# Semaphores for the initial fills in a software-pipelined embedding, attention and top-1 expert tower

A Trainium2 kernel in raw Bass, reviewed for correctness before it was run.

## The reference

~~~python
import numpy as np
import jax
import jax.numpy as jnp
def _softmax(x, axis=-1):
    return jax.nn.softmax(x, axis=axis)
def _gelu(x):
    return jax.nn.gelu(x, approximate=True)
def _silu(x):
    return jax.nn.silu(x)
def _sigmoid(x):
    return jax.nn.sigmoid(x)
def _layernorm(x, axis=-1, eps=1e-05):
    m = jnp.mean(x, axis=axis, keepdims=True)
    v = jnp.var(x, axis=axis, keepdims=True)
    return (x - m) / jnp.sqrt(v + eps)
def _scatter_add(tgt, idx, src, axis=0):
    return tgt.at[idx].add(src)
def _segment_sum(src, seg, n):
    return jax.ops.segment_sum(src, seg, n)
kernel_name = 'mk_lm_tower_d1_tok_ids1024_r4_fee1c9'
def setup_inputs(seed: int=0):
    np.random.seed(seed)
    _w = jnp.asarray
    def _rec_inputs():
        import jax
        import jax.numpy as jnp
        _rk = jax.random.key(seed)
        x = jax.random.randint(jax.random.fold_in(_rk, 1), (8, 256), 0, 31993, jnp.int32)
        return x
    x = _rec_inputs()
    def _L0_tok_setup():
        import jax, jax.numpy as jnp
        import numpy as np
        VOCAB_SIZE = 8000
        EMBED_DIM = 256
        def _trunc_normal(key, shape, lo=-3.0, hi=3.0):
            return jax.random.truncated_normal(key, lo, hi, shape, dtype=jnp.float32)
        key = jax.random.key(seed)
        k_x, k_w = jax.random.split(key)
        x = jax.random.randint(k_x, (4, 512), 0, VOCAB_SIZE, dtype=jnp.int64 if jax.config.read('jax_enable_x64') else jnp.int32)
        embeddings = _trunc_normal(k_w, (VOCAB_SIZE, EMBED_DIM))
        return {'x': x, 'embeddings': embeddings}
    _L0_tok_all = _L0_tok_setup()
    _L0_tok_in = {k: v for k, v in _L0_tok_all.items() if k in ('embeddings',)}
    del _L0_tok_all
    def _L0_attn_setup():
        import jax, jax.numpy as jnp
        import numpy as np
        N_HEADS = 16
        def _rotate_half(t):
            shp = t.shape
            t2 = t.reshape(*shp[:-1], shp[-1] // 2, 2)
            return jnp.stack((-t2[..., 1], t2[..., 0]), axis=-1).reshape(shp)
        key = jax.random.key(seed)
        k1, k2, k3 = jax.random.split(key, 3)
        B, N, D = (2, 512, 256)
        x = jax.random.normal(k1, (B, N, D), dtype=jnp.float32)
        w_qkv = jax.random.normal(k2, (D, 3 * D), dtype=jnp.float32) * D ** (-0.5)
        w_proj = jax.random.normal(k3, (D, D), dtype=jnp.float32) * D ** (-0.5)
        return {'x': x, 'w_qkv': w_qkv, 'w_proj': w_proj}
    _L0_attn_all = _L0_attn_setup()
    _L0_attn_in = {k: v for k, v in _L0_attn_all.items() if k in ('w_qkv', 'w_proj')}
    del _L0_attn_all
    def _L0_ffn_setup():
        import jax, jax.numpy as jnp
        import numpy as np
        B, S, H, E = (2, 2048, 256, 8)
        SCALE = 0.5
        key = jax.random.key(seed)
        k1, k2 = jax.random.split(key)
        x = jax.random.normal(k1, (B, S, H), dtype=jnp.float32)
        gate_w = jax.random.normal(k2, (E, H), dtype=jnp.float32) * 0.02
        coeff = SCALE * (1.0 + 0.05 * jnp.arange(E, dtype=jnp.float32))
        expert_w = coeff[:, None, None] * jnp.eye(H, dtype=jnp.float32)
        return {'x': x, 'gate_w': gate_w, 'expert_w': expert_w}
    _L0_ffn_all = _L0_ffn_setup()
    _L0_ffn_in = {k: v for k, v in _L0_ffn_all.items() if k in ('gate_w', 'expert_w')}
    del _L0_ffn_all
    return {'x': x, 'L0_tok_embeddings': _L0_tok_in['embeddings'], 'L0_attn_w_qkv': _L0_attn_in['w_qkv'], 'L0_attn_w_proj': _L0_attn_in['w_proj'], 'L0_ffn_gate_w': _L0_ffn_in['gate_w'], 'L0_ffn_expert_w': _L0_ffn_in['expert_w']}
def reference(x, L0_tok_embeddings, L0_attn_w_qkv, L0_attn_w_proj, L0_ffn_gate_w, L0_ffn_expert_w):
    import jax
    import jax.numpy as jnp
    def _L0_tok_ref(x, embeddings):
        import jax, jax.numpy as jnp
        import numpy as np
        VOCAB_SIZE = 8000
        EMBED_DIM = 256
        def _trunc_normal(key, shape, lo=-3.0, hi=3.0):
            return jax.random.truncated_normal(key, lo, hi, shape, dtype=jnp.float32)
        vocab_size = embeddings.shape[0]
        onehot = (x[..., None] == jnp.arange(vocab_size)).astype(embeddings.dtype)
        return jnp.einsum('...v,vd->...d', onehot, embeddings)
    def _L0_attn_ref(x, w_qkv, w_proj):
        import jax, jax.numpy as jnp
        import numpy as np
        N_HEADS = 16
        def _rotate_half(t):
            shp = t.shape
            t2 = t.reshape(*shp[:-1], shp[-1] // 2, 2)
            return jnp.stack((-t2[..., 1], t2[..., 0]), axis=-1).reshape(shp)
        B, N, D = x.shape
        H = N_HEADS
        hd = D // H
        qkv = x @ w_qkv
        qkv = qkv.reshape(B, N, 3, H, hd).transpose(2, 0, 3, 1, 4)
        q, k, v = (qkv[0], qkv[1], qkv[2])
        inv_freq = 1.0 / 10000.0 ** (jnp.arange(0, hd, 2, dtype=jnp.float32) / hd)
        freqs = jnp.arange(N, dtype=jnp.float32)[:, None] * inv_freq[None, :]
        sin = jnp.repeat(jnp.sin(freqs), 2, axis=-1)[None, None]
        cos = jnp.repeat(jnp.cos(freqs), 2, axis=-1)[None, None]
        q = q * cos + _rotate_half(q) * sin
        k = k * cos + _rotate_half(k) * sin
        scale = hd ** (-0.5)
        attn = jax.nn.softmax(jnp.einsum('bhqd,bhkd->bhqk', q, k) * scale, axis=-1)
        out = jnp.einsum('bhqk,bhkd->bhqd', attn, v)
        out = out.transpose(0, 2, 1, 3).reshape(B, N, D)
        return out @ w_proj
    def _L0_ffn_ref(x, gate_w, expert_w):
        import jax, jax.numpy as jnp
        import numpy as np
        B, S, H, E = (2, 2048, 256, 8)
        SCALE = 0.5
        scores = jnp.einsum('bsh,eh->bse', x, gate_w)
        chosen = jnp.argmax(scores, axis=-1)
        onehot = jax.nn.one_hot(chosen, gate_w.shape[0], dtype=x.dtype)
        expert_out = jnp.einsum('bsh,efh->bsef', x, expert_w)
        return x + jnp.einsum('bsef,bse->bsf', expert_out, onehot)
    h = _L0_tok_ref(x, L0_tok_embeddings)
    h = h + _L0_attn_ref(_layernorm(h, axis=-1), L0_attn_w_qkv, L0_attn_w_proj)
    h = h + _L0_ffn_ref(_layernorm(h, axis=-1), L0_ffn_gate_w, L0_ffn_expert_w)
    return h
_drawn_inputs = setup_inputs
def setup_inputs(seed=0):
    import zlib
    import numpy as np
    out = dict(_drawn_inputs(seed))
    spreads = {}
    factors = {}
    for name, (base, spread) in spreads.items():
        noise = np.random.default_rng([zlib.crc32(name.encode()), seed]).standard_normal(out[name].shape)
        drawn = base * np.exp(spread * noise) if base else spread * noise
        out[name] = jnp.asarray(drawn.astype(out[name].dtype))
    for name, factor in factors.items():
        out[name] = (out[name] * factor).astype(out[name].dtype)
    return out
~~~

## The kernel before

This version failed with a semaphore race:

~~~text
SemaphoreRace: DVE (I-2406) increments semaphore 116:filled from 2 to 3 and is not ordered after Pool (I-150)'s wait for it >= 2, which can be met by Pool (I-145) (incremented it to 1), Pool (I-146) (incremented it to 2) and also by Pool (I-145) (incremented it to 1) and this update: on hardware the wait may pass after either.
~~~

~~~python
from contextlib import ExitStack
import numpy as np
import concourse.bass as bass
from concourse import mybir
F32 = mybir.dt.float32
F32R = mybir.dt.float32r
I32 = mybir.dt.int32
U32 = mybir.dt.uint32
ALU = mybir.AluOpType
ACT = mybir.ActivationFunctionType
AX = mybir.AxisListType
P = 128
EPS = 1e-5
RING = 8
STRIP = 32
PARTS = 4
N_EXP = 8
def rope_tables(n, hd):
    inv = (1.0 / np.float32(10000.0) ** (np.arange(0, hd, 2, dtype=np.float32) / np.float32(hd))).astype(np.float32)
    angle = np.arange(n, dtype=np.float32)[:, None] * inv[None, :]
    cos = np.repeat(np.cos(angle), 2, axis=-1)
    sin = np.repeat(np.sin(angle), 2, axis=-1)
    sin[:, 0::2] *= -1
    both = np.stack([cos, sin], axis=1).astype(np.float32)
    return np.ascontiguousarray(both.reshape(n // P, P, 2, hd).transpose(1, 0, 2, 3))
def tower(nc, x, emb, w_qkv, w_proj, gate_w, expert_w, rope, ramp, out):
    NB, N, _ = out.shape
    V, D = emb.shape
    HD = rope.shape[3]
    NH = D // HD
    NT = N // P
    C = D // P
    PAIRS = NH // 2
    GROUPS = NH // 4
    HALF = PAIRS // 2
    SCALE = float(HD) ** -0.5
    KS = 3 * HD
    KM = KS + 2
    assert NT == 2 and C == 2 and NH == 16 and HD == 16 and NB % 2 == 0
    with ExitStack() as ctx:
        def sb(name, shape, dt=F32):
            return ctx.enter_context(nc.sbuf_tensor(name, shape, dt))
        def bank(name):
            return ctx.enter_context(nc.psum_tensor(name, [P, 512], F32))
        def sem(name):
            return ctx.enter_context(nc.semaphore(name))
        rope_sb = sb("rope_sb", [P, NT, 2, HD])
        ramp_sb = sb("ramp_sb", [P, N_EXP])
        ident = sb("ident", [P, P])
        ident_r = sb("ident_r", [P, P], F32R)
        neg_half = sb("neg_half", [P, NT])
        wqkv_h = sb("wqkv_h", [P, C, 3 * D], F32R)
        wqkv_l = sb("wqkv_l", [P, C, 3 * D], F32R)
        wp_h = sb("wp_h", [P, C, D], F32R)
        wp_l = sb("wp_l", [P, C, D], F32R)
        ew_raw = sb("ew_raw", [P, C, N_EXP * D])
        ew_h = sb("ew_h", [P, C, N_EXP * D], F32R)
        ew_l = sb("ew_l", [P, C, N_EXP * D], F32R)
        gw_raw = sb("gw_raw", [P, C, N_EXP])
        gw_h = sb("gw_h", [P, C, N_EXP], F32R)
        gw_l = sb("gw_l", [P, C, N_EXP], F32R)
        ids = sb("ids", [P, NB * NT], I32)
        h0 = sb("h0", [P, NB * NT, D])
        f_st = sb("f_st", [P, NT, 6])
        f_mv = sb("f_mv", [P, NT, 2])
        f_ve = sb("f_ve", [P, NT])
        f_rs = sb("f_rs", [P, NT])
        xn = sb("xn", [P, NT, D])
        x_h = sb("x_h", [P, C, NT, P], F32R)
        x_l = sb("x_l", [P, C, NT, P], F32R)
        rope_a = sb("rope_a", [P, NT, 2 * NH, HD])
        rope_b = sb("rope_b", [P, NT, 2 * NH, HD])
        qk = sb("qk", [P, NT, 2 * NH, HD])
        parts = sb("parts", [P, NT, 2 * NH, PARTS, HD], F32R)
        q_stack = [sb(f"q_stack{i}", [P, PAIRS, N], F32R) for i in range(2)]
        k_stack = [sb(f"k_stack{i}", [P, PAIRS, N], F32R) for i in range(2)]
        vals = [sb(f"vals{i}", [P, NT, NH, STRIP]) for i in range(2)]
        neg_max = sb("neg_max", [P, 2, NT, 2, HALF])
        max_parts = sb("max_parts", [P, 2, NT, 2, 2, HALF], F32R)
        max_rows = sb("max_rows", [4 * HALF, 2, N], F32R)
        probs = sb("probs", [P, RING, NT, N])
        wqkv_raw = probs[:, 0:3, :, :].rearrange("p r t n -> p (r t n)").rearrange("p (c n) -> p c n", c=C)
        wp_raw = probs[:, 3, :, :]
        o_t = sb("o_t", [P, GROUPS, N])
        o_rs = sb("o_rs", [P, NT, NH])
        o_n = sb("o_n", [P, NT, NH, HD])
        o_h = sb("o_h", [P, C, NT, P], F32R)
        o_l = sb("o_l", [P, C, NT, P], F32R)
        h1 = sb("h1", [P, NT, D])
        g_st = sb("g_st", [P, NT, 6])
        g_mv = sb("g_mv", [P, NT, 2])
        g_ve = sb("g_ve", [P, NT])
        g_rs = sb("g_rs", [P, NT])
        yn = sb("yn", [P, NT, D])
        y_h = sb("y_h", [P, C, NT, P], F32R)
        y_l = sb("y_l", [P, C, NT, P], F32R)
        base = sb("base", [P, NT, D])
        score = sb("score", [P, NT, N_EXP])
        top = sb("top", [P, NT, 8])
        top_at = sb("top_at", [P, NT, 8], U32)
        mask = sb("mask", [P, NT, N_EXP])
        acc = sb("acc", [P, 2, NT, D])
        res = sb("res", [P, NT, D])
        s_bank = [bank("s_bank0"), bank("s_bank1")]
        f_bank = bank("f_bank")
        t_bank = [bank("t_bank0"), bank("t_bank1")]
        o_bank = bank("o_bank")
        m_bank = [bank("m_bank0"), bank("m_bank1")]
        ids_in, rope_in, wqkv_in, wp_in, ew_in, gw_in = map(sem, "ids_in rope_in wqkv_in wp_in ew_in gw_in".split())
        gathered = [sem(f"gathered{b}") for b in range(NB)]
        h_in = sem("h_in")
        h_zero, filled, ident_ok, identr_ok = map(sem, "h_zero filled ident_ok identr_ok".split())
        wqkv_h_ok, wqkv_l_ok, wp_h_ok, wp_l_ok = map(sem, "wqkv_h_ok wqkv_l_ok wp_h_ok wp_l_ok".split())
        ew_h_ok, ew_l_ok, gw_h_ok, gw_l_ok = map(sem, "ew_h_ok ew_l_ok gw_h_ok gw_l_ok".split())
        f_stats, f_moments, f_var, f_rstd, f_normed = map(sem, "f_stats f_moments f_var f_rstd f_normed".split())
        xt_ps, xh_ok, xl_ok, v_ps, v_ok, qk_ps = map(sem, "xt_ps xh_ok xl_ok v_ps v_ok qk_ps".split())
        roped, rotated, part_h, part_d, part_l = map(sem, "roped rotated part_h part_d part_l".split())
        stack_ps, stack_ok = map(sem, "stack_ps stack_ok".split())
        s_ps, max_ok, mh_ok, ml_ok, mt_ps, mt_ok = map(sem, "s_ps max_ok mh_ok ml_ok mt_ps mt_ok".split())
        m_in = [sem("m_in0"), sem("m_in1")]
        t_ps, exp_ok, o_ps, o_ok = map(sem, "t_ps exp_ok o_ps o_ok".split())
        ot_ps, ors_ok, on_ok, ont_ps, oh_ok, ol_ok, proj_ps, h1_ok = map(
            sem, "ot_ps ors_ok on_ok ont_ps oh_ok ol_ok proj_ps h1_ok".split())
        g_stats, g_moments, g_var, g_rstd, g_normed, base_ok = map(
            sem, "g_stats g_moments g_var g_rstd g_normed base_ok".split())
        yt_ps, yh_ok, yl_ok, gate_ps, score_ok, top_ok, at_ok, mask_ok = map(
            sem, "yt_ps yh_ok yl_ok gate_ps score_ok top_ok at_ok mask_ok".split())
        exp_ps, acc_ok, res_ok, out_ok = map(sem, "expert_ps acc_ok res_ok out_ok".split())
        def steps(engine, step, post):
            step(0, True, False)
            with engine.Fori(0, (NB - 2) // 2) as i:
                step(i * 2 + 1, True, True, 1)
                step(i * 2 + 2, True, True, 0)
            step(NB - 1, False, True)
            post(NB - 1)
        def wait(engine, semaphore, value):
            if not isinstance(value, int) or value > 0:
                engine.wait_ge(semaphore, value)
        def wait_apart(engine, semaphore, value):
            if not isinstance(value, int):
                value = engine.snap(engine.to_reg(value))
            engine.wait_ge(ident_ok, 1)
            wait(engine, semaphore, value)
        block = ctx.enter_context(nc.Block())
        @block.sync
        def _(sp):
            sp.dma_start(ids[:, :], x).then_inc(ids_in, 16)
            sp.dma_start(wqkv_raw, w_qkv.rearrange("(c p) n -> p c n", p=P)).then_inc(wqkv_in, 16)
            sp.dma_start(rope_sb[:, :, :, :], rope).then_inc(rope_in, 16)
            sp.dma_start(ramp_sb[:, :], ramp).then_inc(rope_in, 16)
            sp.dma_start(wp_raw, w_proj.rearrange("(c p) n -> p c n", p=P)).then_inc(wp_in, 16)
            sp.dma_start(gw_raw[:, :, :], gate_w).then_inc(gw_in, 16)
            sp.dma_start(ew_raw[:, :, :], expert_w).then_inc(ew_in, 16)
            def landed(b):
                sp.wait_ge(gathered[b], 16 * NT)
                sp.sem_inc(h_in, 1)
            def maximum(b, p):
                for u in range(2):
                    wait(sp, mt_ok, b * 2 + u + 1)
                    for par in range(2):
                        r = 64 * par + KS
                        sp.dma_start(q_stack[p][r:r + 2, HALF * u:HALF * u + HALF, :].bitcast(F32),
                                     max_rows[2 * HALF * par:2 * HALF * (par + 1), u, :].bitcast(F32)).then_inc(m_in[u], 16)
            def post(b):
                wait(sp, res_ok, b + 1)
                sp.dma_start(out[b].rearrange("(t p) d -> p t d", p=P), res[:, :, :]).then_inc(out_ok, 16)
            def step(b, front, last, p=None):
                p = b % 2 if p is None else p
                if front:
                    maximum(b + 1, 1 - p)
                if last:
                    post(b - 1)
            landed(0)
            landed(1)
            maximum(0, 0)
            for b in range(2, NB):
                landed(b)
            steps(sp, step, post)
            sp.wait_ge(out_ok, 16 * NB)
        @block.gpsimd
        def _(pool):
            g = nc.gpsimd
            g.memset(ident[:, :], 0.0).then_inc(filled, 1)
            g.memset(neg_half[:, :], -0.5).then_inc(filled, 1)
            pool.wait_ge(filled, 2)
            g.affine_select(out=ident[:, :], in_=ident[:, :], compare_op=ALU.not_equal, fill=1.0, base=0,
                            pattern=[[-1, P]], channel_multiplier=1).then_inc(ident_ok, 1)
            pool.wait_ge(ids_in, 16)
            for j in range(NB * NT):
                pool.wait_ge(h_zero, j // NT + 1)
                g.indirect_dma_start(h0[:, j, :], None, emb, bass.IndirectOffsetOnAxis(ap=ids[:, j:j + 1], axis=0),
                                     bounds_check=V - 1, oob_is_err=False).then_inc(gathered[j // NT], 16)
            def front(b):
                wait_apart(pool, f_moments, b * NT + NT)
                g.tensor_scalar(f_ve[:, :], f_mv[:, :, 1], EPS, None, ALU.add).then_inc(f_var, 1)
                wait(pool, f_var, b + 1)
                g.tensor_tensor(f_rs[:, :], f_ve[:, :], neg_half[:, :], ALU.pow).then_inc(f_rstd, 1)
                for t in range(NT):
                    wait_apart(pool, rotated, b * NT + t + 1)
                    g.tensor_copy(parts[:, t, 0:NH, 2, :], qk[:, t, 0:NH, :]).then_inc(part_d, 1)
                    g.tensor_copy(parts[:, t, NH:2 * NH, 1, :], qk[:, t, NH:2 * NH, :]).then_inc(part_d, 1)
            def post(b):
                wait_apart(pool, g_moments, b * NT + NT)
                g.tensor_scalar(g_ve[:, :], g_mv[:, :, 1], EPS, None, ALU.add).then_inc(g_var, 1)
                wait(pool, g_var, b + 1)
                g.tensor_tensor(g_rs[:, :], g_ve[:, :], neg_half[:, :], ALU.pow).then_inc(g_rstd, 1)
                wait(pool, g_normed, b * NT + NT)
                g.tensor_tensor(base[:, :, :], h1[:, :, :], yn[:, :, :], ALU.add).then_inc(base_ok, 1)
            def finish(b):
                wait(pool, acc_ok, b * 16 + 16)
                wait(pool, out_ok, b * 16)
                g.tensor_tensor(res[:, :, :], acc[:, 0, :, :], acc[:, 1, :, :], ALU.add).then_inc(res_ok, 1)
            def expert_weights():
                pool.wait_ge(gw_h_ok, 1)
                g.tensor_tensor(gw_l[:, :, :], gw_raw[:, :, :], gw_h[:, :, :].bitcast(F32), ALU.subtract).then_inc(gw_l_ok, 1)
                for k in range(8):
                    pool.wait_ge(ew_h_ok, k + 1)
                    w = slice(k % 4 * 2 * D, (k % 4 + 1) * 2 * D)
                    g.tensor_tensor(ew_l[:, k // 4, w], ew_raw[:, k // 4, w], ew_h[:, k // 4, w].bitcast(F32),
                                    ALU.subtract).then_inc(ew_l_ok, 1)
            def step(b, f, last, p=None):
                if f:
                    front(b + 1)
                if not last:
                    expert_weights()
                if last:
                    post(b - 1)
                    finish(b - 1)
            def tail(b):
                post(b)
                finish(b)
            front(0)
            steps(pool, step, tail)
        @block.tensor
        def _(pe):
            mm = nc.tensor.matmul
            tr = nc.tensor.transpose
            def product(o, xh, xl, wh, wl):
                n = 0
                for c in range(C):
                    for a, w in ((xh, wh), (xl, wh), (xh, wl)):
                        m = mm(o, a(c), w(c), start=(n == 0), stop=(n == 3 * C - 1))
                        n += 1
                return m
            def x_transpose(b):
                wait(pe, mt_ok, b * 2)
                wait(pe, f_normed, b * NT + NT)
                for c in range(C):
                    for t in range(NT):
                        k = (c * NT + t) * P
                        m = tr(f_bank[:, k:k + P], xn[:, t, c * P:(c + 1) * P], ident[:, :])
                m.then_inc(xt_ps, 1)
            def project(b):
                wait(pe, xl_ok, b + 1)
                for t in range(NT):
                    m = product(f_bank[:, t * D:(t + 1) * D], lambda c: x_h[:, c, t, :], lambda c: x_l[:, c, t, :],
                                lambda c: wqkv_h[:, c, 2 * D:3 * D], lambda c: wqkv_l[:, c, 2 * D:3 * D])
                m.then_inc(v_ps, 1)
                wait(pe, max_ok, b * NH)
                for t in range(NT):
                    product(s_bank[t][:, :], lambda c: x_h[:, c, t, :], lambda c: x_l[:, c, t, :],
                            lambda c: wqkv_h[:, c, 0:2 * D], lambda c: wqkv_l[:, c, 0:2 * D]).then_inc(qk_ps, 1)
            def stack(b, k):
                t, kind, half = k // 4, k % 4 // 2, k % 2
                if k % 4 == 0:
                    wait(pe, part_h, b * NT + t + 1)
                    wait(pe, part_d, b * 2 * NT + 2 * t + 2)
                    wait(pe, part_l, b * 2 * NT + 2 * t + 2)
                if k < 2:
                    wait(pe, roped, b * 2 * NT + 2 * NT)
                else:
                    wait(pe, stack_ok, b * 8 + k - 1)
                for j in range(HALF):
                    h = kind * NH + 2 * (half * HALF + j)
                    m = tr(s_bank[k % 2][:, j * P:(j + 1) * P].bitcast(F32R),
                           parts[:, t, h:h + 2, :, :].rearrange("p h a d -> p (h a d)"), ident_r[:, :])
                m.then_inc(stack_ps, 1)
            def scores(b, p, h):
                if h == 0:
                    wait(pe, stack_ok, b * 8 + 8)
                if h >= 2:
                    wait(pe, max_ok, b * NH + h - 1)
                r = 64 * (h % 2)
                for t in range(NT):
                    m = mm(s_bank[h % 2][:, t * N:(t + 1) * N], q_stack[p][r:r + KS, h // 2, t * P:(t + 1) * P],
                           k_stack[p][r:r + KS, h // 2, :], start=True, stop=True)
                m.then_inc(s_ps, 1)
            def max_transpose(b, u):
                if u == 0:
                    wait(pe, v_ok, b + 1)
                wait(pe, mt_ok, b * 2 + u)
                wait(pe, ml_ok, b * 2 + u + 1)
                for t in range(NT):
                    m = tr(f_bank[0:4 * HALF, t * P:(t + 1) * P].bitcast(F32R),
                           max_parts[:, u, t, :, :, :].rearrange("p a b c -> p (a b c)"), ident_r[:, :])
                m.then_inc(mt_ps, 1)
            def t_scores(b, p, h):
                if h % 8 == 0:
                    wait(pe, m_in[h // 8], b * 32 + 32)
                wait(pe, exp_ok, b * NH + h - 1)
                r = 64 * (h % 2)
                for c in range(NT):
                    m = mm(t_bank[h % 2][:, c * N:(c + 1) * N], k_stack[p][r:r + KM, h // 2, c * P:(c + 1) * P],
                           q_stack[p][r:r + KM, h // 2, :], start=True, stop=True)
                m.then_inc(t_ps, 1)
            def outputs(b, p, g):
                wait(pe, exp_ok, b * NH + 4 * g + 4)
                wait(pe, o_ok, b * GROUPS + g)
                for c in range(NT):
                    for j in range(4):
                        m = mm(o_bank[STRIP * j:STRIP * (j + 1), 0:N], vals[p][:, c, 4 * g + j, :],
                               probs[:, (4 * g + j) % RING, c, :], start=(c == 0), stop=(c == NT - 1),
                               skip_group_check=True)
                m.then_inc(o_ps, 1)
            def o_transpose(b):
                wait(pe, o_ok, b * GROUPS + GROUPS)
                wait(pe, acc_ok, b * 16)
                for t in range(NT):
                    for g in range(GROUPS):
                        m = tr(m_bank[t][:, g * P:(g + 1) * P], o_t[:, g, t * P:(t + 1) * P], ident[:, :])
                    m.then_inc(ot_ps, 1)
            def on_transpose(b):
                wait(pe, on_ok, b * NT + NT)
                for c in range(C):
                    for t in range(NT):
                        k = (c * NT + t) * P
                        m = tr(m_bank[0][:, k:k + P],
                               o_n[:, t, c * NH // C:(c + 1) * NH // C, :].rearrange("p h d -> p (h d)"), ident[:, :])
                m.then_inc(ont_ps, 1)
            def out_project(b):
                wait(pe, ol_ok, b + 1)
                for t in range(NT):
                    m = product(m_bank[1][:, t * D:(t + 1) * D], lambda c: o_h[:, c, t, :], lambda c: o_l[:, c, t, :],
                                lambda c: wp_h[:, c, :], lambda c: wp_l[:, c, :])
                m.then_inc(proj_ps, 1)
            def y_transpose(b):
                wait(pe, g_normed, b * NT + NT)
                for c in range(C):
                    for t in range(NT):
                        k = (c * NT + t) * P
                        m = tr(m_bank[0][:, k:k + P], yn[:, t, c * P:(c + 1) * P], ident[:, :])
                m.then_inc(yt_ps, 1)
            def gate(b):
                wait(pe, yl_ok, b + 1)
                for t in range(NT):
                    m = product(m_bank[1][:, t * N_EXP:(t + 1) * N_EXP], lambda c: y_h[:, c, t, :],
                                lambda c: y_l[:, c, t, :], lambda c: gw_h[:, c, :], lambda c: gw_l[:, c, :])
                m.then_inc(gate_ps, 1)
            def experts(b, n):
                u, t = n // NT, n % NT
                if n == 0:
                    wait(pe, score_ok, b + 1)
                if n >= 2:
                    wait(pe, acc_ok, b * 16 + 2 * (n - 2) + 2)
                product(m_bank[t][:, :], lambda c: y_h[:, c, t, :], lambda c: y_l[:, c, t, :],
                        lambda c: ew_h[:, c, 2 * u * D:2 * (u + 1) * D],
                        lambda c: ew_l[:, c, 2 * u * D:2 * (u + 1) * D]).then_inc(exp_ps, 1)
            def step(b, front, last, p=None):
                p = b % 2 if p is None else p
                for s in range(8):
                    t_scores(b, p, 2 * s)
                    t_scores(b, p, 2 * s + 1)
                    if front:
                        if s == 0:
                            x_transpose(b + 1)
                        if s == 1:
                            project(b + 1)
                        if s in (2, 3):
                            for k in range(4 * (s - 2), 4 * (s - 2) + 4):
                                stack(b + 1, k)
                        if s >= 4:
                            for h in range(4 * (s - 4), 4 * (s - 4) + 4):
                                scores(b + 1, 1 - p, h)
                        if s == 6:
                            max_transpose(b + 1, 0)
                    if s % 2 == 0 and s > 0:
                        outputs(b, p, s // 2 - 1)
                    if last:
                        if s == 0:
                            o_transpose(b - 1)
                        if s == 1:
                            on_transpose(b - 1)
                        if s == 2:
                            out_project(b - 1)
                        if s == 3:
                            y_transpose(b - 1)
                        if s == 4:
                            gate(b - 1)
                        if s >= 5:
                            for n in range(*((0, 2), (2, 5), (5, 8))[s - 5]):
                                experts(b - 1, n)
                outputs(b, p, 3)
                if front:
                    max_transpose(b + 1, 1)
                if not last:
                    pe.wait_ge(gw_l_ok, 1)
                    pe.wait_ge(ew_l_ok, N_EXP)
            def post(b):
                o_transpose(b)
                on_transpose(b)
                out_project(b)
                y_transpose(b)
                gate(b)
                for n in range(8):
                    experts(b, n)
            pe.wait_ge(ident_ok, 1)
            pe.wait_ge(identr_ok, 1)
            pe.wait_ge(filled, 5)
            x_transpose(0)
            pe.wait_ge(wqkv_l_ok, C)
            project(0)
            for k in range(8):
                stack(0, k)
            for h in range(NH):
                scores(0, 0, h)
                if h == 9:
                    max_transpose(0, 0)
            max_transpose(0, 1)
            pe.wait_ge(wp_l_ok, 1)
            steps(pe, step, post)
        @block.scalar
        def _(act):
            def copy(o, i):
                return nc.scalar.activation(o, i, ACT.Copy)
            def x_high(b):
                wait(act, xt_ps, b + 1)
                copy(x_h[:, :, :, :].rearrange("p c t n -> p (c t n)"), f_bank[:, :]).then_inc(xh_ok, 1)
            def values(b, p):
                wait(act, v_ps, b + 1)
                copy(vals[p][:, :, :, 0:HD], f_bank[:, :].rearrange("p (t h d) -> p t h d", t=NT, h=NH)).then_inc(v_ok, 1)
            def high(b, t):
                wait(act, rotated, b * NT + t + 1)
                copy(parts[:, t, :, 0, :], qk[:, t, :, :]).then_inc(part_h, 1)
            def stack(b, p, k):
                t, kind, half = k // 4, k % 4 // 2, k % 2
                wait(act, stack_ps, b * 8 + k + 1)
                to = (q_stack, k_stack)[kind][p]
                copy(to[:, half * HALF:(half + 1) * HALF, t * P:(t + 1) * P],
                     s_bank[k % 2][:, :].rearrange("p (j n) -> p j n", j=HALF)).then_inc(stack_ok, 1)
            def max_row(b, u):
                wait(act, mt_ps, b * 2 + u + 1)
                copy(max_rows[:, u, :], f_bank[0:4 * HALF, 0:N]).then_inc(mt_ok, 1)
            def exp(b, h):
                wait(act, t_ps, b * NH + h + 1)
                if h % 4 == 0:
                    wait(act, o_ps, b * GROUPS + h // 4 - 1)
                nc.scalar.activation(probs[:, h % RING, :, :].rearrange("p c n -> p (c n)"), t_bank[h % 2][:, :],
                                     ACT.Exp, scale=SCALE).then_inc(exp_ok, 1)
            def outputs(b, g):
                wait(act, o_ps, b * GROUPS + g + 1)
                if g == 0:
                    wait(act, ot_ps, b * NT)
                copy(o_t[:, g, :], o_bank[:, 0:N]).then_inc(o_ok, 1)
            def o_high(b):
                wait(act, ont_ps, b + 1)
                copy(o_h[:, :, :, :].rearrange("p c t n -> p (c t n)"), m_bank[0][:, :]).then_inc(oh_ok, 1)
            def y_high(b):
                wait(act, yt_ps, b + 1)
                copy(y_h[:, :, :, :].rearrange("p c t n -> p (c t n)"), m_bank[0][:, :]).then_inc(yh_ok, 1)
            def expert_weights(k):
                if k == 0:
                    act.wait_ge(ew_in, 16)
                w = slice(k % 4 * 2 * D, (k % 4 + 1) * 2 * D)
                copy(ew_h[:, k // 4, w], ew_raw[:, k // 4, w]).then_inc(ew_h_ok, 1)
            def step(b, front, last, p=None):
                p = b % 2 if p is None else p
                for s in range(8):
                    exp(b, 2 * s)
                    exp(b, 2 * s + 1)
                    if front:
                        if s == 0:
                            x_high(b + 1)
                        if s == 1:
                            values(b + 1, 1 - p)
                        if s == 2:
                            high(b + 1, 0)
                            high(b + 1, 1)
                        if s in (2, 3):
                            for k in range(4 * (s - 2), 4 * (s - 2) + 4):
                                stack(b + 1, 1 - p, k)
                        if s == 6:
                            max_row(b + 1, 0)
                    if s % 2 == 0 and s > 0:
                        outputs(b, s // 2 - 1)
                    if last:
                        if s == 1:
                            o_high(b - 1)
                        if s == 3:
                            y_high(b - 1)
                    else:
                        expert_weights(s)
                outputs(b, 3)
                if front:
                    max_row(b + 1, 1)
            def post(b):
                o_high(b)
                y_high(b)
            act.wait_ge(wqkv_in, 16)
            for c in range(C):
                copy(wqkv_h[:, c, :], wqkv_raw[:, c, :]).then_inc(wqkv_h_ok, 1)
            act.wait_ge(wp_in, 16)
            copy(wp_h[:, :, :], wp_raw).then_inc(wp_h_ok, 1)
            act.wait_ge(gw_in, 16)
            copy(gw_h[:, :, :], gw_raw[:, :, :]).then_inc(gw_h_ok, 1)
            x_high(0)
            act.wait_ge(filled, 5)
            values(0, 0)
            high(0, 0)
            high(0, 1)
            for k in range(8):
                stack(0, 0, k)
            max_row(0, 0)
            max_row(0, 1)
            steps(act, step, post)
        @block.vector
        def _(dve):
            v = nc.vector
            def norm_stats(b, src, st, mv, stats, moments):
                for t in range(NT):
                    v.bn_stats(st[:, t, :], src(t)).then_inc(stats, 1)
                for t in range(NT):
                    wait_apart(dve, stats, b * NT + t + 1)
                    v.bn_aggr(mv[:, t, :], st[:, t, :]).then_inc(moments, 1)
            def normed(src, dst, mv, rs, done):
                for t in range(NT):
                    v.tensor_scalar(dst[:, t, :], src(t), mv[:, t, 0:1], rs[:, t:t + 1],
                                    ALU.subtract, ALU.mult).then_inc(done, 1)
            def f_norm_a(b):
                wait(dve, h_in, b + 1)
                norm_stats(b, lambda t: h0[:, b * NT + t, :], f_st, f_mv, f_stats, f_moments)
            def f_norm_b(b):
                wait(dve, f_rstd, b + 1)
                normed(lambda t: h0[:, b * NT + t, :], xn, f_mv, f_rs, f_normed)
            def x_low(b):
                wait(dve, xh_ok, b + 1)
                v.tensor_tensor(x_l[:, :, :, :].rearrange("p c t n -> p (c t n)"), f_bank[:, :],
                                x_h[:, :, :, :].rearrange("p c t n -> p (c t n)").bitcast(F32),
                                ALU.subtract).then_inc(xl_ok, 1)
            def rotate(b):
                for t in range(NT):
                    wait(dve, qk_ps, b * NT + t + 1)
                    src = s_bank[t][:, :].rearrange("p (h d) -> p h d", d=HD)
                    cos = rope_sb[:, t, 0:1, :].broadcast_to([P, 2 * NH, HD])
                    v.tensor_tensor(rope_a[:, t, :, :], src, cos, ALU.mult).then_inc(roped, 1)
                    swap = s_bank[t][:, :].rearrange("p (h i two) -> p h i two", two=2, i=HD // 2)[:, :, :, ::-1]
                    sin = rope_sb[:, t, 1:2, :].broadcast_to([P, 2 * NH, HD]).rearrange("p h (i two) -> p h i two", two=2)
                    v.tensor_tensor(rope_b[:, t, :, :].rearrange("p h (i two) -> p h i two", two=2), swap, sin,
                                    ALU.mult).then_inc(roped, 1)
            def rotated_sum(b, t):
                wait(dve, roped, b * 2 * NT + 2 * t + 2)
                v.tensor_tensor(qk[:, t, :, :], rope_a[:, t, :, :], rope_b[:, t, :, :], ALU.add).then_inc(rotated, 1)
            def low(b, t):
                wait(dve, part_h, b * NT + t + 1)
                for kind, a in ((0, 1), (1, 2)):
                    hs = slice(kind * NH, (kind + 1) * NH)
                    v.tensor_tensor(parts[:, t, hs, a, :], qk[:, t, hs, :], parts[:, t, hs, 0, :].bitcast(F32),
                                    ALU.subtract).then_inc(part_l, 1)
            def maximum(b, h):
                wait(dve, s_ps, b * NH + h + 1)
                pair = h // 2
                v.tensor_reduce(neg_max[:, pair // HALF, :, h % 2, pair % HALF],
                                s_bank[h % 2][:, :].rearrange("p (t n) -> p t n", t=NT), AX.X, ALU.max,
                                negate=True).then_inc(max_ok, 1)
            def max_split(b, u):
                wait(dve, max_ok, b * NH + 8 * u + 8)
                v.tensor_copy(max_parts[:, u, :, :, 0, :], neg_max[:, u, :, :, :]).then_inc(mh_ok, 1)
                wait(dve, mh_ok, b * 2 + u + 1)
                v.tensor_tensor(max_parts[:, u, :, :, 1, :], neg_max[:, u, :, :, :],
                                max_parts[:, u, :, :, 0, :].bitcast(F32), ALU.subtract).then_inc(ml_ok, 1)
            def o_norm(b):
                for t in range(NT):
                    wait(dve, ot_ps, b * NT + t + 1)
                    v.reciprocal(o_rs[:, t, :],
                                 m_bank[t][:, :].rearrange("p (h s) -> p h s", s=STRIP)[:, :, HD]).then_inc(ors_ok, 1)
                for t in range(NT):
                    wait(dve, ors_ok, b * NT + t + 1)
                    v.tensor_tensor(o_n[:, t, :, :], m_bank[t][:, :].rearrange("p (h s) -> p h s", s=STRIP)[:, :, 0:HD],
                                    o_rs[:, t, :].rearrange("p (h o) -> p h o", o=1).broadcast_to([P, NH, HD]),
                                    ALU.mult).then_inc(on_ok, 1)
            def o_low(b):
                wait(dve, oh_ok, b + 1)
                v.tensor_tensor(o_l[:, :, :, :].rearrange("p c t n -> p (c t n)"), m_bank[0][:, :],
                                o_h[:, :, :, :].rearrange("p c t n -> p (c t n)").bitcast(F32),
                                ALU.subtract).then_inc(ol_ok, 1)
            def residual(b):
                wait(dve, proj_ps, b + 1)
                for t in range(NT):
                    v.tensor_tensor(h1[:, t, :], m_bank[1][:, t * D:(t + 1) * D], h0[:, b * NT + t, :],
                                    ALU.add).then_inc(h1_ok, 1)
                wait(dve, h1_ok, b * NT + NT)
                norm_stats(b, lambda t: h1[:, t, :], g_st, g_mv, g_stats, g_moments)
            def g_norm_b(b):
                wait(dve, g_rstd, b + 1)
                normed(lambda t: h1[:, t, :], yn, g_mv, g_rs, g_normed)
            def y_low(b):
                wait(dve, yh_ok, b + 1)
                v.tensor_tensor(y_l[:, :, :, :].rearrange("p c t n -> p (c t n)"), m_bank[0][:, :],
                                y_h[:, :, :, :].rearrange("p c t n -> p (c t n)").bitcast(F32),
                                ALU.subtract).then_inc(yl_ok, 1)
            def choose(b):
                wait(dve, gate_ps, b + 1)
                v.tensor_copy(score[:, :, :], m_bank[1][:, 0:NT * N_EXP].rearrange("p (t e) -> p t e", t=NT)).then_inc(score_ok, 1)
                wait_apart(dve, score_ok, b + 1)
                for t in range(NT):
                    v.max(top[:, t, :], score[:, t, :]).then_inc(top_ok, 1)
                for t in range(NT):
                    wait_apart(dve, top_ok, b * NT + t + 1)
                    v.max_index(top_at[:, t, :], top[:, t, :], score[:, t, :]).then_inc(at_ok, 1)
                for t in range(NT):
                    wait(dve, at_ok, b * NT + t + 1)
                    v.tensor_scalar(mask[:, t, :], ramp_sb[:, :], top_at[:, t, 0:1], None, ALU.is_equal).then_inc(mask_ok, 1)
            def select(b, n):
                u, t = n // NT, n % NT
                wait(dve, exp_ps, b * 8 + n + 1)
                if n == 0:
                    wait(dve, mask_ok, b * NT + NT)
                    wait(dve, base_ok, b + 1)
                    wait(dve, res_ok, b)
                for j in range(2):
                    e = 2 * u + j
                    y = m_bank[t][:, j * D:(j + 1) * D]
                    if u == 0 and j == 1:
                        v.tensor_scalar(acc[:, 1, t, :], y, mask[:, t, e:e + 1], None, ALU.mult).then_inc(acc_ok, 1)
                        continue
                    if u > 0:
                        wait(dve, acc_ok, b * 16 + 2 * (n - 2) + j + 1)
                    v.scalar_tensor_tensor(out=acc[:, j, t, :], in0=y, scalar=mask[:, t, e:e + 1],
                                           in1=base[:, t, :] if u == 0 else acc[:, j, t, :],
                                           op0=ALU.mult, op1=ALU.add).then_inc(acc_ok, 1)
            def step(b, front, last, p=None):
                for s in range(8):
                    if last:
                        if s == 0:
                            o_norm(b - 1)
                        if s == 1:
                            o_low(b - 1)
                        if s == 2:
                            residual(b - 1)
                        if s == 3:
                            g_norm_b(b - 1)
                            y_low(b - 1)
                        if s == 4:
                            choose(b - 1)
                    if front:
                        if s == 0:
                            f_norm_a(b + 1)
                            f_norm_b(b + 1)
                            x_low(b + 1)
                        if s == 1:
                            rotate(b + 1)
                            rotated_sum(b + 1, 0)
                            rotated_sum(b + 1, 1)
                        if s == 2:
                            low(b + 1, 0)
                            low(b + 1, 1)
                        if s >= 4:
                            for h in range(4 * (s - 4), 4 * (s - 4) + 4):
                                maximum(b + 1, h)
                            if s == 5:
                                max_split(b + 1, 0)
                            if s == 7:
                                max_split(b + 1, 1)
                    if last and s >= 5:
                        for n in range(*((0, 2), (2, 5), (5, 8))[s - 5]):
                            select(b - 1, n)
            def post(b):
                o_norm(b)
                o_low(b)
                residual(b)
                g_norm_b(b)
                y_low(b)
                choose(b)
                for n in range(8):
                    select(b, n)
            for b in range(NB):
                v.memset(h0[:, b * NT:(b + 1) * NT, :], 0.0).then_inc(h_zero, 1)
            for t in range(NT):
                v.memset(parts[:, t, :, 3, :].bitcast(F32), 0.0).then_inc(filled, 1)
            for i in range(2):
                v.memset(vals[i][:, :, :, HD:STRIP], 0.0).then_inc(h_zero, 1)
            dve.wait_ge(filled, 4)
            dve.wait_ge(h_zero, NB + 2)
            v.memset(parts[:, :, NH:2 * NH, 3, 0:2].bitcast(F32), 1.0).then_inc(filled, 1)
            for i in range(2):
                v.memset(vals[i][:, :, :, HD:HD + 1], 1.0).then_inc(filled, 1)
            dve.wait_ge(ident_ok, 1)
            v.tensor_copy(ident_r[:, :], ident[:, :]).then_inc(identr_ok, 1)
            dve.wait_ge(wqkv_h_ok, C)
            for c in range(C):
                v.tensor_tensor(wqkv_l[:, c, :], wqkv_raw[:, c, :], wqkv_h[:, c, :].bitcast(F32),
                                ALU.subtract).then_inc(wqkv_l_ok, 1)
            dve.wait_ge(rope_in, 32)
            f_norm_a(0)
            f_norm_b(0)
            x_low(0)
            rotate(0)
            rotated_sum(0, 0)
            rotated_sum(0, 1)
            low(0, 0)
            low(0, 1)
            for h in range(NH):
                maximum(0, h)
                if h % 8 == 7:
                    max_split(0, h // 8)
            dve.wait_ge(wp_h_ok, 1)
            v.tensor_tensor(wp_l[:, :, :], wp_raw, wp_h[:, :, :].bitcast(F32), ALU.subtract).then_inc(wp_l_ok, 1)
            steps(dve, step, post)
def kernel(x, L0_tok_embeddings, L0_attn_w_qkv, L0_attn_w_proj, L0_ffn_gate_w, L0_ffn_expert_w):
    import concourse.bacc as bacc
    from concourse.bass_utils import run_bass_kernel_spmd
    def rows(a):
        a = a.reshape(-1, P, *a.shape[1:])
        return np.ascontiguousarray(a.swapaxes(0, 1))
    d = L0_tok_embeddings.shape[1]
    arrays = {
        "x": rows(np.asarray(x).reshape(-1)),
        "emb": np.ascontiguousarray(L0_tok_embeddings),
        "w_qkv": np.ascontiguousarray(L0_attn_w_qkv),
        "w_proj": np.ascontiguousarray(L0_attn_w_proj),
        "gate_w": rows(np.asarray(L0_ffn_gate_w).T),
        "expert_w": rows(np.asarray(L0_ffn_expert_w).transpose(2, 0, 1).reshape(d, -1)),
        "rope": rope_tables(x.shape[1], 16),
        "ramp": np.ascontiguousarray(np.broadcast_to(np.arange(N_EXP, dtype=np.float32), (P, N_EXP))),
    }
    nc = bacc.Bacc("TRN2", target_bir_lowering=False, num_devices=1)
    args = [nc.dram_tensor(f"in_{n}", a.shape, mybir.dt.from_np(a.dtype), kind="ExternalInput").ap()
            for n, a in arrays.items()]
    out = nc.dram_tensor("out", (*x.shape, d), F32, kind="ExternalOutput").ap()
    tower(nc, *args, out)
    r = run_bass_kernel_spmd(nc, [{f"in_{n}": a for n, a in arrays.items()}], core_ids=[0])
    return r.results[0]["out"]
~~~

## The change

The kernel gathers token embeddings, then runs one attention layer and one top-1 expert layer per batch. The front half of batch b+1 and the back half of batch b-1 are interleaved with the softmax of batch b across five engines. This change gives the two GpSimd fills (`ident`, `neg_half`) their own semaphore, `pool_filled`, so that `filled` counts only VectorE's fills of `parts` and `vals`. The waits on `filled` are restated as `NT` and `NT + 3` to match the new count.

~~~diff
--- before.py
+++ after.py
@@ -108,9 +108,9 @@
         m_bank = [bank("m_bank0"), bank("m_bank1")]
         ids_in, rope_in, wqkv_in, wp_in, ew_in, gw_in = map(sem, "ids_in rope_in wqkv_in wp_in ew_in gw_in".split())
         gathered = [sem(f"gathered{b}") for b in range(NB)]
         h_in = sem("h_in")
-        h_zero, filled, ident_ok, identr_ok = map(sem, "h_zero filled ident_ok identr_ok".split())
+        h_zero, filled, pool_filled, ident_ok, identr_ok = map(sem, "h_zero filled pool_filled ident_ok identr_ok".split())
         wqkv_h_ok, wqkv_l_ok, wp_h_ok, wp_l_ok = map(sem, "wqkv_h_ok wqkv_l_ok wp_h_ok wp_l_ok".split())
         ew_h_ok, ew_l_ok, gw_h_ok, gw_l_ok = map(sem, "ew_h_ok ew_l_ok gw_h_ok gw_l_ok".split())
         f_stats, f_moments, f_var, f_rstd, f_normed = map(sem, "f_stats f_moments f_var f_rstd f_normed".split())
         xt_ps, xh_ok, xl_ok, v_ps, v_ok, qk_ps = map(sem, "xt_ps xh_ok xl_ok v_ps v_ok qk_ps".split())
@@ -179,11 +179,11 @@
             sp.wait_ge(out_ok, 16 * NB)
         @block.gpsimd
         def _(pool):
             g = nc.gpsimd
-            g.memset(ident[:, :], 0.0).then_inc(filled, 1)
-            g.memset(neg_half[:, :], -0.5).then_inc(filled, 1)
-            pool.wait_ge(filled, 2)
+            g.memset(ident[:, :], 0.0).then_inc(pool_filled, 1)
+            g.memset(neg_half[:, :], -0.5).then_inc(pool_filled, 1)
+            pool.wait_ge(pool_filled, 2)
             g.affine_select(out=ident[:, :], in_=ident[:, :], compare_op=ALU.not_equal, fill=1.0, base=0,
                             pattern=[[-1, P]], channel_multiplier=1).then_inc(ident_ok, 1)
             pool.wait_ge(ids_in, 16)
             for j in range(NB * NT):
@@ -404,9 +404,9 @@
                 for n in range(8):
                     experts(b, n)
             pe.wait_ge(ident_ok, 1)
             pe.wait_ge(identr_ok, 1)
-            pe.wait_ge(filled, 5)
+            pe.wait_ge(filled, NT + 3)
             x_transpose(0)
             pe.wait_ge(wqkv_l_ok, C)
             project(0)
             for k in range(8):
@@ -502,9 +502,9 @@
             copy(wp_h[:, :, :], wp_raw).then_inc(wp_h_ok, 1)
             act.wait_ge(gw_in, 16)
             copy(gw_h[:, :, :], gw_raw[:, :, :]).then_inc(gw_h_ok, 1)
             x_high(0)
-            act.wait_ge(filled, 5)
+            act.wait_ge(filled, NT + 3)
             values(0, 0)
             high(0, 0)
             high(0, 1)
             for k in range(8):
@@ -677,9 +677,9 @@
             for t in range(NT):
                 v.memset(parts[:, t, :, 3, :].bitcast(F32), 0.0).then_inc(filled, 1)
             for i in range(2):
                 v.memset(vals[i][:, :, :, HD:STRIP], 0.0).then_inc(h_zero, 1)
-            dve.wait_ge(filled, 4)
+            dve.wait_ge(filled, NT)
             dve.wait_ge(h_zero, NB + 2)
             v.memset(parts[:, :, NH:2 * NH, 3, 0:2].bitcast(F32), 1.0).then_inc(filled, 1)
             for i in range(2):
                 v.memset(vals[i][:, :, :, HD:HD + 1], 1.0).then_inc(filled, 1)
~~~

## The check

The check is the build for the chip, then a run in the instruction-level simulator with its race detector on. The run must end, and the outputs must be finite and agree with the reference within bounds. The ways it can end:

A. it passes
B. a data race: two accesses to the same memory (SBUF, PSUM or DRAM) that nothing orders, a PSUM bank conflict among them
C. a semaphore race: a wait that different increments can meet, or an increment or clear that is not ordered with a wait and can change what the wait sees
D. deadlock or hang: instructions wait on each other for ever, whether the build finds the cycle, the simulator stops, or the run times out
E. NaN or inf turns up in an output or on the way
F. wrong values: finite, but they differ from the reference by more than the check allows
G. a read of memory that was never written or still holds another tile's data, or an access out of bounds
H. the build refuses the kernel: no space, an operand or instruction that the hardware rules do not allow, or a check of the builder such as low-precision accumulation
I. the chip stops the program with an error

## The review, before the run

**The changed semaphores.** `pool_filled` gets two increments, both from Pool, and Pool waits for 2. `filled` now gets increments only from VectorE: NT = 2 zero fills of `parts`, one ones fill, and two ones fills of `vals`. That makes 5 = `NT + 3`, the value PE and ACT wait for. VectorE's own `filled >= NT` covers exactly the two zero fills that the ones fill overlaps. The reported ambiguity is gone.

**Other semaphores.**
- Every compute semaphore has one incrementing engine.
- `rope_in` and each `gathered[b]` get two DMAs and are awaited at the full 32.
- `m_in[u]` gets 32 per batch. The DMAs of batch b+1 follow `mt_ok`, which follows PE's max transposes. PE issues those after its `m_in` waits at h = 0 and h = 8.
- `out_ok` has one DMA in flight.

**Buffers found safe.**
- `probs` aliases `wqkv_raw` and `wp_raw`. PE waits for `wqkv_l_ok` and `wp_l_ok` before any `t_ps`, so `exp` cannot overwrite them early.
- The `probs` ring of 8 is guarded by `o_ps >= b*4 + h//4 - 1`, which is right for h = 0, 4, 8 and 12.
- `s_bank`: `max_ok >= b*16+h-1` and `stack_ok >= b*8+k-1` each release the right bank.
- `f_bank`: `mt_ok`, `xl_ok` and `v_ok` separate its PE writers from its ACT and VectorE readers.
- `o_bank`: the four accumulation groups sit in four different quadrants, and `o_ok` guards reuse.
- `acc`, `base` and `res` are guarded by `res_ok`, `acc_ok` and `out_ok`.
- All four slots of `parts` are written before the stack transposes, and `vals` is filled to 32 columns.

**Numerics.** The high/low split yields hh + lh + hl. Rows 48 and 49 carry the negated maximum against ones. Out-of-range ids leave zero rows, matching the one-hot reference. Nothing here should give NaN.

**Engine order across a pipelined step.** This deserves the least trust. Each engine runs its own in-order stream and meets the others only through semaphores (the Trainium skill, "Trainium Architecture — The Big Picture"). The order of front and back work within one `s` must therefore agree across engines wherever each side would otherwise wait for the other's later work.

PE at s == 0 runs front work first: `x_transpose(b + 1)`, and later in the same trip `o_transpose(b - 1)` under `if last`. VectorE at s == 0 does the reverse: `o_norm(b - 1)` under `if last`, then `f_norm_a(b + 1)` and `f_norm_b(b + 1)`.

Step 0 has `last=False`, so the conflict does not arise there. The prologue and step 0 trace through to the end. `f_normed` reaches 2 in the prologue and 4 in step 0, which satisfies `x_transpose(1)`.

Step 1 is the first step in the `Fori`, with front and last both true:
- PE issues `t_scores(1, …)` for heads 0 and 1, then `x_transpose(2)`. That executes `wait(pe, f_normed, b * NT + NT)`, which is f_normed >= 6. The count is 4.
- The fifth and sixth increments come from `f_norm_b(2)`, which VectorE runs only after `o_norm(0)`.
- VectorE is in `o_norm(0)` at `wait(dve, ot_ps, b * NT + t + 1)`, which is ot_ps >= 1. The count is 0.
- The first `ot_ps` increment comes from `o_transpose(0)`. Its only call in step 1 stands after `x_transpose(2)` in PE's stream, and step 0 skipped it.

PE waits for VectorE and VectorE waits for PE. Pool is stuck in `front(2)` on `f_moments >= 6`. ACT is stuck in `x_high(2)` on `xt_ps`. SP is stuck on `mt_ok >= 5`. No other engine increments `f_normed` or `ot_ps`, so nothing breaks the cycle.

The earlier version had the same order. Its race was reported at the initial fills, before step 1 could be reached.

**Could something fail sooner?** The earlier version already reached the simulator, so a build refusal is unlikely. No race turned up in the prologue or step 0.

Chances: A 3%, B 3%, C 3%, D 87%, E 1%, F 1%, G 1%, H 1%, I 0%.

Forecast: D

## The result

The version deadlocked.

~~~text
DeadlockException: Deadlock detected!
simulate(): machine quiescent with 16 timeline(s) still parked — deadlock:
  core 0 I-101: parked on SemWait { wait: SyncWait { sync_type: semaphore, id: 151, ant_name: Some("mt_ok"), wait_mode: sem_ge_reg, wait_value: None, wait_reg: Some("SP_tmp_98") }, receive_overhead_ns: 0 }
  core 0 I-2057: parked on SemWait { wait: SyncWait { sync_type: semaphore, id: 133, ant_name: Some("xt_ps"), wait_mode: sem_ge_reg, wait_value: None, wait_reg: Some("Activation_tmp_2054") }, receive_overhead_ns: 8 }
  core 0 I-2059: parked on DeviceAcquire { device: Engine { engine: Activation, component: WAIT_STAGE }, role: OTHER, parts: DeviceParts { mask: 65535, mode: 0 } }
  core 0 I-2575: parked on SemWait { wait: SyncWait { sync_type: semaphore, id: 158, ant_name: Some("ot_ps"), wait_mode: sem_ge_reg, wait_value: None, wait_reg: Some("DVE_tmp_2572") }, receive_overhead_ns: 7 }
  core 0 I-2577: parked on DeviceAcquire { device: Engine { engine: DVE, component: WAIT_STAGE }, role: OTHER, parts: DeviceParts { mask: 65535, mode: 0 } }
  core 0 I-277: parked on SemWait { wait: SyncWait { sync_type: semaphore, id: 129, ant_name: Some("f_moments"), wait_mode: sem_ge_reg, wait_value: None, wait_reg: Some("Pool_Pool_tmp_271_snap_273") }, receive_overhead_ns: 35 }
  core 0 I-279: parked on DeviceAcquire { device: Engine { engine: Pool, component: WAIT_STAGE }, role: OTHER, parts: DeviceParts { mask: 65535, mode: 0 } }
  core 0 I-3347: parked on DeviceAcquire { device: Engine { engine: PE, component: WAIT_STAGE }, role: OTHER, parts: DeviceParts { mask: 65535, mode: 0 } }
  core 0 I-780: parked on DeviceAcquire { device: Engine { engine: PE, component: WAIT_STAGE }, role: OTHER, parts: DeviceParts { mask: 65535, mode: 0 } }
  core 0 I-780: parked on SemWait { wait: SyncWait { sync_type: semaphore, id: 132, ant_name: Some("f_normed"), wait_mode: sem_ge_reg, wait_value: None, wait_reg: Some("PE_tmp_777") }, receive_overhead_ns: 29 }
  core 0 I-781: parked on DeviceAcquire { device: Engine { engine: PE, component: WAIT_STAGE }, role: OTHER, parts: DeviceParts { mask: 65535, mode: 0 } }
  core 0 I-782: parked on DeviceAcquire { device: Engine { engine: PE, component: WAIT_STAGE }, role: OTHER, parts: DeviceParts { mask: 65535, mode: 0 } }
  core 0 I-783: parked on DeviceAcquire { device: Engine { engine: PE, component: WAIT_STAGE }, role: OTHER, parts: DeviceParts { mask: 65535, mode: 0 } }
  Core 0: DVE waits for PE, PE waits for DVE.
  The program has branches, so an instruction said to be still to come may never run.
[cut]
~~~

## The repair

A later version passed the same check. Against the failing version:

~~~diff
--- before.py
+++ after.py
@@ -360,6 +360,20 @@
                 for s in range(8):
                     t_scores(b, p, 2 * s)
                     t_scores(b, p, 2 * s + 1)
+                    if last:
+                        if s == 0:
+                            o_transpose(b - 1)
+                        if s == 1:
+                            on_transpose(b - 1)
+                        if s == 2:
+                            out_project(b - 1)
+                        if s == 3:
+                            y_transpose(b - 1)
+                        if s == 4:
+                            gate(b - 1)
+                        if s >= 5:
+                            for n in range(*((0, 2), (2, 5), (5, 8))[s - 5]):
+                                experts(b - 1, n)
                     if front:
                         if s == 0:
                             x_transpose(b + 1)
@@ -375,20 +389,6 @@
                             max_transpose(b + 1, 0)
                     if s % 2 == 0 and s > 0:
                         outputs(b, p, s // 2 - 1)
-                    if last:
-                        if s == 0:
-                            o_transpose(b - 1)
-                        if s == 1:
-                            on_transpose(b - 1)
-                        if s == 2:
-                            out_project(b - 1)
-                        if s == 3:
-                            y_transpose(b - 1)
-                        if s == 4:
-                            gate(b - 1)
-                        if s >= 5:
-                            for n in range(*((0, 2), (2, 5), (5, 8))[s - 5]):
-                                experts(b - 1, n)
                 outputs(b, p, 3)
                 if front:
                     max_transpose(b + 1, 1)
@@ -467,6 +467,13 @@
                 for s in range(8):
                     exp(b, 2 * s)
                     exp(b, 2 * s + 1)
+                    if last:
+                        if s == 1:
+                            o_high(b - 1)
+                        if s == 3:
+                            y_high(b - 1)
+                    else:
+                        expert_weights(s)
                     if front:
                         if s == 0:
                             x_high(b + 1)
@@ -482,13 +489,6 @@
                             max_row(b + 1, 0)
                     if s % 2 == 0 and s > 0:
                         outputs(b, s // 2 - 1)
-                    if last:
-                        if s == 1:
-                            o_high(b - 1)
-                        if s == 3:
-                            y_high(b - 1)
-                    else:
-                        expert_weights(s)
                 outputs(b, 3)
                 if front:
                     max_row(b + 1, 1)
@@ -641,6 +641,9 @@
                             y_low(b - 1)
                         if s == 4:
                             choose(b - 1)
+                        if s >= 5:
+                            for n in range(*((0, 2), (2, 5), (5, 8))[s - 5]):
+                                select(b - 1, n)
                     if front:
                         if s == 0:
                             f_norm_a(b + 1)
@@ -660,9 +663,6 @@
                                 max_split(b + 1, 0)
                             if s == 7:
                                 max_split(b + 1, 1)
-                    if last and s >= 5:
-                        for n in range(*((0, 2), (2, 5), (5, 8))[s - 5]):
-                            select(b - 1, n)
             def post(b):
                 o_norm(b)
                 o_low(b)
~~~

## Which parts matter

Each of these was run through the same check:

- only the part of the repair at lines 363 to 363 (from `if front:`) of the failing version: failed with a data race ("PsumBankConflict: PSUM bank conflict (core 0): Activation READ(m_bank0) and the earlier PE WRITE(m_bank0) both use PSUM bank 6, partitions 0-31, and nothing orders them: the earlier instruction is PE instruction #316 and engine Activation is only synchronized with PE instructions through #300. Two engines may not access one 2048-byte PSUM bank within the same 32-partition quadrant at the same time, reads included and whether or not their bytes overlap (here partitions 0-127 on PE and 0-127 on Activation): the bank is one single-ported RAM per partition a")
- only the part of the repair at lines 470 to 470 (from `if front:`) of the failing version: failed with a data race ("RaceCondition: Single-core race (core 0) / WRITE(ew_h) without proper synchronization with prior op WRITE(ew_h) which is Activation instruction #21, but this WRITE is only synchronized with Activation instructions through #18. / Prior Instruction I-1956 : ACT Activation wait:S[ew_in]>=16 out=[dt.float32r@ew_h_set:[[4096, 128], [1, 512]]] in=[dt.float32@ew_raw_set:[[4096, 128], [1, 512]], 0, 1, 0] func=ActivationFunctionType.Copy  update:S[ew_h_ok]++1")
- the repair without its part at lines 378 to 391 (from `if last:`) of the failing version: failed with a data race ("PsumBankConflict: PSUM bank conflict (core 0): PE WRITE(m_bank0) and the earlier DVE READ(m_bank0) both use PSUM bank 6, partitions 0-31, and nothing orders them: the earlier instruction is DVE instruction #105 and engine PE is only synchronized with DVE instructions through #104. Two engines may not access one 2048-byte PSUM bank within the same 32-partition quadrant at the same time, reads included and whether or not their bytes overlap (here partitions 0-127 on DVE and 0-127 on PE): the bank is one single-ported RAM per partition and the hardware does")
- the repair without its part at lines 485 to 491 (from `if last:`) of the failing version: failed with a data race ("RaceCondition: Single-core race (core 0) / WRITE(ew_h) without proper synchronization with prior op WRITE(ew_h) which is Activation instruction #21, but this WRITE is only synchronized with Activation instructions through #18. / Prior Instruction I-1956 : ACT Activation wait:S[ew_in]>=16 out=[dt.float32r@ew_h_set:[[4096, 128], [1, 512]]] in=[dt.float32@ew_raw_set:[[4096, 128], [1, 512]], 0, 1, 0] func=ActivationFunctionType.Copy  update:S[ew_h_ok]++1")
- only the part of the repair at lines 378 to 391 (from `if last:`) of the failing version: deadlocked, as before
- only the part of the repair at lines 485 to 491 (from `if last:`) of the failing version: deadlocked, as before

## Why

**The fault.** PE and VectorE take the back half of batch b-1 and the front half of batch b+1 in opposite orders at s == 0, 1, 2 and 4 (at s >= 5 both take the front half first). Each order is sound alone, but the engines are in-order streams that meet only at semaphores.

**Code order, PE, trip s == 0 of a step with front and last true:** `t_scores`, then `x_transpose(b + 1)` under `if front:`, then `o_transpose(b - 1)` under `if last:`.

**Code order, VectorE, same trip:** `o_norm(b - 1)` under `if last:`, then `f_norm_a(b + 1)` and `f_norm_b(b + 1)`.

**Counts.** Step 0 has `last` false, so it runs no back half and passes. Step 1, the first step in the `Fori`, is the first with both halves.
- PE's waiter is `wait(pe, f_normed, b * NT + NT)` for batch 2, which needs 6. Batches 0 and 1 gave 4. The fifth comes from `f_norm_b(2)`, which stands after `o_norm(0)` in VectorE's stream.
- VectorE's waiter is `wait(dve, ot_ps, b * NT + t + 1)` for batch 0, which needs 1. The count is 0. Its first increment comes from `o_transpose(0)`, which stands after `x_transpose(2)` in PE's stream.

Each engine's missing increment therefore lies behind the other's wait. The tool prints this pair: PE I-780 on `f_normed`, VectorE I-2575 on `ot_ps`, and "DVE waits for PE, PE waits for DVE." The others follow. Pool waits for `f_moments`, ACT for `xt_ps` and SP for `mt_ok`. All five waits are of mode `sem_ge_reg`, which fits waits inside the loop. The tool prints no values, so the exact step comes from the count above.

The `pool_filled` change did its own job. No semaphore race is reported, and the run got far enough to meet an order that was already there.

**The repair.** It moves PE's `if last:` block ahead of `if front:`, so `o_transpose(0)` is issued before the wait on `f_normed`. That cures the cycle; no check is silenced. The run with only the inserted PE block shows it. That run failed on an ACT read of `m_bank0`, and ACT first makes such a read in `o_high`, after `x_high(2)`, where it had been parked. Its bank conflict comes from the old block still being there, so PE does the work twice. The full repair without the removal conflicts on `m_bank0` too. Insertion and removal are one move. Removal alone deadlocks, since the loop then never produces `ot_ps`.

**The VectorE part.** It moves `select` ahead of `maximum` for s >= 5. By the code the PE move needs it. At s == 6 PE now runs `experts(n=4)` first, which waits for acc_ok >= b*16 + 6. That is the third `select`. In the old VectorE order that `select` stands after `maximum` of heads 8 to 11, whose `s_ps` PE issues after the experts. A PE move without the VectorE move should deadlock there (not run).

**The ACT part.** ACT has no back-half work at s == 0, so it cannot affect this cycle. By the trace the old ACT order also fits the new PE and VectorE orders (not run). The `ew_h` races in the two ACT runs come from `expert_weights` being present twice, in step 0, and say nothing of the deadlock. Removing the ACT block alone also deadlocks. Its message is not printed, and by the code it would stop in step 0, where Pool waits for `ew_h_ok`.

**Not settled.** No clean move on one engine was run. Putting VectorE's back half after its front half for s <= 4, with PE and ACT untouched, also makes the orders agree by the trace (not run).

## On a chip

The chip would hang too, since both waits need increments that stand behind the other wait in in-order streams. This rests on the code and on the Trainium skill, "Debugging Trainium Hangs", which names an unsatisfiable set of semaphore waits as a usual cause of kernel-level hangs; no chip run is shown.

## The review in hindsight

The review was right, in letter and in cause. The deciding step was to set the streams side by side at s == 0: PE issues `x_transpose(b + 1)` before `o_transpose(b - 1)`, while "VectorE at s == 0 does the reverse". It then gave the counts, f_normed 4 against 6 and ot_ps 0 against 1, at the first step where front and last are both true. It also placed Pool, ACT and SP on `f_moments`, `xt_ps` and `mt_ok`, the semaphores the tool prints for them.

It closed the changed semaphores by counting (2 on `pool_filled`, 5 on `filled`) and then went on to lines the diff does not touch, where the fault lay. No real flaw shows in the part that decided the forecast.

## What to carry to other kernels

When a pipelined kernel interleaves two batches in one trip, write down each engine's order of front and back work for every trip and compare them; a pair in opposite order deadlocks as soon as each side waits for the other's later work. Begin with the first step in which both halves run, because the prologue and a step with one half hide the conflict. When one engine's order is changed, check the other engines' orders at every later trip as well. A repair that clears an early semaphore race may only let the run reach an older fault.
